# A change to a kernel

A Trainium2 kernel in Tile. Each change is traced through the code before it is run; then its result is given, and at the end why.

## The kernel

This version passes the check below.

~~~python
from contextlib import ExitStack
import concourse.bass as bass
import concourse.tile as tile
from concourse import mybir
from concourse.masks import make_identity
from concourse._compat import with_exitstack
F32 = mybir.dt.float32
AF = mybir.ActivationFunctionType
ALU = mybir.AluOpType
PSUM = bass.MemoryType.PSUM
DRAM = bass.MemoryType.DRAM
P = 128
EPS = 1e-5
@with_exitstack
def triangle_then_gated_row_kernel(ctx: ExitStack, tc: tile.TileContext, a: dict, out: bass.AP):
    nc = tc.nc
    x = a["x"].rearrange("b i j c -> (b i) j c")
    y = out.rearrange("b i j c -> (b i) j c")
    N, _, C = x.shape
    H = a["L0_conv_Wl"].shape[1]
    assert C == P and H == P and N % P == 0
    NB = N // P
    G = 64
    NG = N // G
    XR = 8
    KEEP = 2
    RG = 4
    A = 14
    cpool = ctx.enter_context(tc.tile_pool(name="const", bufs=1))
    dpool = ctx.enter_context(tc.tile_pool(name="scratch", bufs=1, space=DRAM))
    lr_d = dpool.tile([H, N, N, 2], F32, name="lr_d")
    core_d = dpool.tile([N, H, N], F32, name="core_d")
    rstd_d = dpool.tile([N, N], F32, name="rstd_d")
    def seq(ins):
        return tc.keep_in_program_order(ins)
    def const(shape, name):
        return cpool.tile(shape, F32, tag=name, name=name)
    def load(dst, src, queue=nc.sync):
        seq(queue.dma_start(out=dst, in_=src))
    def column(name, queue=nc.sync):
        t = const([P, 1], "col_" + name)
        load(t, a[name].rearrange("(p o) -> p o", o=1), queue)
        return t
    def matrix(name):
        t = const([P, P], "mat_" + name)
        load(t, a[name])
        return t
    chunks = [(kb, ig, c) for kb in range(NB) for ig in range(NG) for c in range(G // XR)]
    kept = {(NB - 1, ig): None for ig in range(NG - KEEP, NG)}
    end2 = ctx.enter_context(ExitStack())
    with ExitStack() as ctx2:
        lrp = ctx2.enter_context(tc.tile_pool(name="lr", bufs=2))
        inp = ctx2.enter_context(tc.tile_pool(name="p2in", bufs=3))
        loaded2 = {}
        def load_h(h):
            if h < H:
                t = inp.tile([P, NB, N, 2], F32, tag="lrh", name="lrh")
                src = lr_d[h].rearrange("(b p) i s -> p b (i s)", p=P)
                i1 = 2 * G * (NG - KEEP)
                dst = t.rearrange("p b i s -> p b (i s)")
                seq(nc.sync.dma_start(out=dst[:, :NB - 1], in_=src[:, :NB - 1]))
                seq(nc.sync.dma_start(out=dst[:, NB - 1, :i1], in_=src[:, NB - 1, :i1]))
                loaded2[h] = t
        with tc.tile_pool(name="p1x", bufs=6, side="right") as xp, \
             tc.tile_pool(name="p1w", bufs=3, side="right") as wp, \
             tc.tile_pool(name="p1s", bufs=5, side="right") as sp, \
             tc.tile_pool(name="p1t", bufs=2, space=PSUM) as tps, \
             tc.tile_pool(name="p1p", bufs=3, space=PSUM) as pps:
            NQ = XR // 4
            AHEAD = NQ + 4
            HS = H // 8
            loaded, normed = {}, {}
            lr, full = {}, []
            def load_chunk(n, queue=nc.sync):
                if n < len(chunks):
                    kb, ig, c = chunks[n]
                    i0 = ig * G + c * XR
                    xt = xp.tile([P, XR, C], F32, tag="xt", name="xt")
                    seq(queue.dma_start(
                        out=xt, in_=x[i0:i0 + XR, kb * P:(kb + 1) * P, :].rearrange("i k c -> k i c")
                    ))
                    loaded[n] = xt
            for n in range(2):
                load_chunk(n)
            stage = lrp.tile([P, H, G, 2], F32, tag="lr", name="stage").rearrange("p h i s -> p (h i s)")
            wst, wcat = stage[:, 0:4 * H], stage[:, 4 * H:8 * H]
            bst, bcat = stage[0:1, 8 * H:12 * H], stage[0:1, 12 * H:16 * H]
            m1, d = stage[:, 16 * H:17 * H], stage[:, 17 * H:17 * H + 1]
            sides = ("l", "r", "lg", "rg")
            for n, w in enumerate(sides):
                load(wst[:, n * H:(n + 1) * H], a["L0_conv_W" + w], nc.scalar)
            g0, b0 = column("L0_conv_norm_g", nc.scalar), column("L0_conv_norm_b", nc.scalar)
            for n, b in enumerate(sides):
                load(bst[:, n * H:(n + 1) * H], a["L0_conv_b" + b].rearrange("(o h) -> o h", o=1), nc.scalar)
            for n in range(2, 6):
                load_chunk(n, nc.scalar)
            ident = const([P, P], "ident")
            make_identity(nc, ident)
            avg = const([P, P], "avg")
            seq(nc.vector.memset(avg, 1.0 / P))
            mhalf = const([P, 16], "mhalf")
            seq(nc.vector.memset(mhalf, -0.5))
            warm = const([P, 1], "warm")
            seq(nc.scalar.activation(warm, mhalf[:, 0:1], AF.Sigmoid))
            wz = const([P, 4 * H], "wz")
            p1 = pps.tile([P, 2, 4 * H], F32, tag="pr", name="p1")
            def fold():
                for t, st in ((wcat, wst), (bcat, bst)):
                    for g in range(2):
                        seq(nc.vector.tensor_copy(
                            t[:, g * 2 * H:(g + 1) * 2 * H].rearrange("p (h s) -> p s h", s=2),
                            st[:, g * 2 * H:(g + 1) * 2 * H].rearrange("p (s h) -> p s h", s=2),
                        ))
                seq(nc.vector.tensor_sub(d, b0, g0))
                seq(nc.vector.tensor_scalar(m1, avg, d, None, ALU.mult))
                seq(nc.tensor.matmul(p1[:, 0], lhsT=m1, rhs=wcat, start=True, stop=False))
                seq(nc.tensor.matmul(p1[:, 0], lhsT=avg[0:1, :], rhs=bcat, start=False, stop=True))
            def weights():
                seq(nc.vector.scalar_tensor_tensor(wz, wcat, g0, p1[:, 0], ALU.mult, ALU.add))
            wc = const([P, C], "wc")
            bz = const([P, 1], "bz")
            later = []
            def after(kind, name):
                shape, view = ([P, 1], "(p o) -> p o") if kind == "col" else ([P, P], None)
                t = const(shape, kind + "_" + name)
                later.append((t, a[name].rearrange(view, o=1) if view else a[name]))
                return t
            go, bo = after("col", "L0_conv_onorm_g"), after("col", "L0_conv_onorm_b")
            wout0, bout0 = after("mat", "L0_conv_Wout"), after("col", "L0_conv_bout")
            wg0, bg0 = after("mat", "L0_conv_Wg"), after("col", "L0_conv_bg")
            wleft, bleft = after("mat", "L1_conv_W_left"), after("col", "L1_conv_b_left")
            weq, beq = after("mat", "L1_conv_W_eq"), after("col", "L1_conv_b_eq")
            wright, bright = after("mat", "L1_conv_W_right"), after("col", "L1_conv_b_right")
            wgate, bgate = after("mat", "L1_conv_W_gate"), after("col", "L1_conv_b_gate")
            wout1, bout1 = after("mat", "L1_conv_W_out"), after("col", "L1_conv_b_out")
            lns, lnb = const([P, C], "lns"), const([P, C], "lnb")
            later.append((lns, a["L1_conv_ln_scale"].partition_broadcast(P)))
            later.append((lnb, a["L1_conv_ln_bias"].partition_broadcast(P)))
            def late_weights():
                ps = tps.tile([P, 4, P], F32, tag="pt", name="pw")
                m2 = wp.tile([P, 4, C], F32, tag="z", name="m2")[:, 0]
                seq(nc.vector.tensor_scalar(m2, avg, go, -1.0, ALU.mult, ALU.mult))
                seq(nc.tensor.matmul(ps[:, 0], lhsT=m2, rhs=wout0, start=True, stop=True))
                seq(nc.vector.scalar_tensor_tensor(wc, wout0, go, ps[:, 0], ALU.mult, ALU.add))
                seq(nc.tensor.matmul(ps[:, 1, 0:1], lhsT=wout0, rhs=bo, start=True, stop=True))
                seq(nc.vector.tensor_add(bz, ps[:, 1, 0:1], bout0))
                seq(nc.vector.tensor_add(wleft, wleft, weq))
                seq(nc.vector.tensor_add(bleft, bleft, beq))
                for n, (w, b) in enumerate(((wleft, bleft), (wgate, bgate), (wright, bright))):
                    p4 = ps[:, 2, n:n + 1]
                    seq(nc.tensor.matmul(p4, lhsT=w, rhs=bout1, start=True, stop=True))
                    seq(nc.vector.tensor_sub(b, b, p4))
                seq(nc.vector.tensor_scalar(bright, bright, float(N), None, ALU.mult))
                seq(nc.vector.tensor_scalar(lns, lns, -1.0, None, ALU.mult))
            def stats(n, q, half):
                if q == 0 and half == 0:
                    normed[n] = [sp.tile(s, F32, tag=t, name=t) for t, s in
                                 (("st", [P, XR, 6]), ("mv", [P, XR, 2]), ("rs", [P, XR]), ("sh", [P, XR]))]
                st, mv, rs, sh = normed[n]
                r0 = 4 * q + 2 * half
                for r in range(r0, r0 + 2):
                    seq(nc.vector.bn_stats(st[:, r, :], loaded[n][:, r, :]))
                for r in range(r0, r0 + 2):
                    seq(nc.vector.bn_aggr(mv[:, r, :], st[:, r, :]))
            def powers(n, q):
                if q == NQ - 1:
                    _, mv, rs, sh = normed[n]
                    seq(nc.gpsimd.tensor_scalar(rs, mv[:, :, 1], EPS, 1.0, ALU.add, ALU.mult))
                    seq(nc.gpsimd.tensor_tensor(rs, rs, mhalf[:, :XR], ALU.pow))
                    seq(nc.gpsimd.tensor_tensor(sh, mv[:, :, 0], rs, ALU.mult))
                    seq(nc.gpsimd.tensor_scalar(sh, sh, -1.0, 1.0, ALU.mult, ALU.add))
            def scale(n, q):
                xt, (_, _, rs, sh) = loaded[n], normed[n]
                z = wp.tile([P, 4, C], F32, tag="z", name="z")
                for r in range(4):
                    rr = 4 * q + r
                    seq(nc.gpsimd.tensor_scalar(
                        z[:, r, :], xt[:, rr, :], rs[:, rr:rr + 1], sh[:, rr:rr + 1], ALU.mult, ALU.add
                    ))
                return z
            def front(z):
                pt = tps.tile([P, 4, P], F32, tag="pt", name="pt")
                for r in range(4):
                    seq(nc.tensor.transpose(pt[:, r, :], z[:, r, :], ident))
                zt = wp.tile([P, 4, P], F32, tag="zt", name="zt")
                seq(nc.scalar.copy(zt, pt))
                return zt
            def store_slice():
                if full:
                    kb, ig, hs, t = full.pop(0)
                    seq(nc.sync.dma_start(
                        out=lr_d[hs:hs + HS, kb * P:(kb + 1) * P, ig * G:(ig + 1) * G, :].rearrange(
                            "h k i s -> k h (i s)"),
                        in_=t[:, hs:hs + HS].rearrange("k h i s -> k h (i s)"),
                    ))
            def back(n, q, zt, half):
                kb, ig, c = chunks[n]
                if c == 0 and q == 0 and half == 0:
                    lr[kb, ig] = lrp.tile([P, H, G, 2], F32, tag="lr", name="lr")
                t = lr[kb, ig]
                pr = pps.tile([P, 2, 4 * H], F32, tag="pr", name="pr")
                for r in range(2):
                    seq(nc.tensor.matmul(pr[:, r, :], lhsT=zt[:, 2 * half + r, :], rhs=wz, start=True, stop=True))
                sg = wp.tile([P, 2, 2 * H], F32, tag="sg", name="sg")
                seq(nc.scalar.activation(sg, pr[:, :, 2 * H:], AF.Sigmoid))
                i0 = c * XR + 4 * q + 2 * half
                seq(nc.vector.tensor_tensor(
                    t[:, :, i0:i0 + 2, :],
                    pr[:, :, :2 * H].rearrange("k i (h s) -> k h i s", s=2),
                    sg.rearrange("k i (h s) -> k h i s", s=2),
                    ALU.mult,
                ))
                if c == G // XR - 1 and q == NQ - 1 and half == 1:
                    if (kb, ig) in kept:
                        kept[kb, ig] = t
                    else:
                        full.extend((kb, ig, hs, t) for hs in range(0, H, HS))
            steps = [(n, q) for n in range(len(chunks)) for q in range(NQ)]
            zs = {}
            for k in range(AHEAD):
                for half in range(2):
                    stats(*steps[k], half)
                if k == 1:
                    fold()
                if k == 2:
                    weights()
                if k < AHEAD - 1:
                    powers(*steps[k])
                if k == 1:
                    zs = {j: scale(*steps[j]) for j in range(2)}
                    zt = front(zs.pop(0))
            for k, (n, q) in enumerate(steps):
                ahead = None
                if k + 2 < len(steps):
                    zs[k + 2] = scale(*steps[k + 2])
                if k + AHEAD - 1 < len(steps):
                    powers(*steps[k + AHEAD - 1])
                for half in range(2):
                    back(n, q, zt, half)
                    if half == 0 and k + 1 < len(steps):
                        ahead = front(zs.pop(k + 1))
                    if k + AHEAD < len(steps):
                        stats(*steps[k + AHEAD], half)
                zt = ahead
                if q == NQ - 1:
                    del loaded[n], normed[n]
                    load_chunk(n + 6)
                store_slice()
                if k == 4:
                    for t, src in later:
                        load(t, src)
                if k == 20:
                    late_weights()
                if k == len(steps) - 2 * G // 4 + 16:
                    assert not full
                    for h in range(3):
                        load_h(h)
        rrp, spool, rp = (end2.enter_context(tc.tile_pool(name=n, bufs=b, side="right", reuse_waits="tile"))
                     for n, b in (("p2r", 2), ("stats", 1), ("rstd", 2)))
        with tc.tile_pool(name="p2out", bufs=2, side="right", reuse_waits="tile") as op, \
             tc.tile_pool(name="p2sq", bufs=1, side="right", reuse_waits="tile") as qp, \
             tc.tile_pool(name="p2ps", bufs=2, space=PSUM, reuse_waits="tile") as ps:
            csum = spool.tile([P, NB, N], F32, name="csum")
            csq = spool.tile([P, NB, N], F32, name="csq")
            seq(nc.vector.memset(csum, 0.0))
            seq(nc.vector.memset(csq, 0.0))
            right = {}
            def fill(h):
                if h < H:
                    t = loaded2[h]
                    rr = right[h] = rrp.tile([P, NB, N], F32, tag="rr", name="rr")
                    i1 = G * (NG - KEEP)
                    seq(nc.gpsimd.tensor_copy(rr[:, :NB - 1], t[:, :NB - 1, :, 1]))
                    seq(nc.gpsimd.tensor_copy(rr[:, NB - 1, :i1], t[:, NB - 1, :i1, 1]))
                    for (kb, ig), lrt in kept.items():
                        i = slice(ig * G, (ig + 1) * G)
                        seq(nc.gpsimd.tensor_copy(t[:, kb, i, 0], lrt[:, h, :, 0]))
                        seq(nc.gpsimd.tensor_copy(rr[:, kb, i], lrt[:, h, :, 1]))
            fill(0)
            for h in range(H):
                fill(h + 1)
                t, rr = loaded2.pop(h), right.pop(h)
                pc = ps.tile([P, NB, 512], F32, tag="pc", name="pc")
                for kb in range(NB):
                    for ib in range(NB):
                        seq(nc.tensor.matmul(
                            pc[:, ib, :N], lhsT=t[:, kb, ib * P:(ib + 1) * P, 0], rhs=rr[:, kb],
                            start=(kb == 0), stop=(kb == NB - 1),
                        ))
                ct = op.tile([P, NB, N], F32, tag="ct", name="ct")
                seq(nc.scalar.copy(ct, pc[:, :, :N]))
                sq = qp.tile([P, NB, N], F32, tag="sq", name="sq")
                seq(nc.scalar.activation(sq, ct, AF.Square))
                seq(nc.vector.tensor_add(csum, csum, ct))
                seq(nc.vector.tensor_add(csq, csq, sq))
                load_h(h + 3)
                queue = nc.sync if h < H - 3 else nc.scalar
                seq(queue.dma_start(out=core_d[:, h, :].rearrange("(b p) j -> p b j", p=P), in_=ct))
    with ExitStack() as ctx3:
        def pool(name, bufs, **kw):
            return ctx3.enter_context(tc.tile_pool(name=name, bufs=bufs, reuse_waits="tile", **kw))
        xip, fp, inp, op = pool("p3x", 4), pool("p3f", A + 4), pool("p3in", 3), pool("p3out", 3)
        wp, lp, sp = pool("p3w", 4), pool("p3l", 7), pool("p3s", 4)
        ps, ps2 = pool("p3ps", 4, space=PSUM), pool("p3ps2", 4, space=PSUM)
        def bank(name):
            return ps.tile([P, 512], F32, tag="bank", name=name)
        def work(name, pool=wp):
            return pool.tile([P, N], F32, tag=name, name=name)
        cols = [slice(b * P, (b + 1) * P) for b in range(NB)]
        lnsb = lns.unsqueeze(1).to_broadcast([P, NB, C])
        lnbb = lnb.unsqueeze(1).to_broadcast([P, NB, C])
        rows, yts, pair, quad, xin, cin = {}, {}, {}, {}, {}, {}
        def load_x(i0):
            if i0 < N:
                xt = xin[i0] = xip.tile([P, RG, NB, C], F32, tag="xt", name="xt")
                seq(nc.sync.dma_start(out=xt, in_=x[i0:i0 + RG].rearrange("i (b p) c -> p i b c", p=P)))
        def load_core(i0):
            if i0 < N:
                ct = inp.tile([P, RG, N], F32, tag="ct", name="ct")
                seq(nc.sync.dma_start(out=ct, in_=core_d[i0:i0 + RG].rearrange("i h j -> h i j")))
                rt = inp.tile([P, RG, N], F32, tag="rt", name="rt")
                seq(nc.sync.dma_start(
                    out=rt.rearrange("p i j -> p (i j)"),
                    in_=rstd_d[i0:i0 + RG].rearrange("i j -> (i j)").partition_broadcast(P),
                ))
                cin[i0] = ct, rt
        def rstd():
            def temp(tag, bufs):
                return rp.tile([P, N], F32, tag=tag, name=tag, bufs=bufs)
            w = [(temp("ve", NB), temp("r", NB)) for _ in range(NB)]
            for b, (ve, r) in enumerate(w):
                m = temp("m", 2)
                seq(nc.vector.scalar_tensor_tensor(m, csum[:, b], 1.0 / (H * H), csum[:, b], ALU.mult, ALU.mult))
                seq(nc.vector.scalar_tensor_tensor(ve, csq[:, b], 1.0 / H, m, ALU.mult, ALU.subtract))
                seq(nc.vector.tensor_scalar(ve, ve, 0.0, EPS, ALU.max, ALU.add))
                seq(nc.scalar.activation(r, ve, AF.Sqrt))
            for b, (ve, r) in enumerate(w):
                m = temp("m", 2)
                seq(nc.vector.reciprocal(m, r))
                seq(nc.vector.tensor_mul(r, m, m))
                seq(nc.vector.scalar_tensor_tensor(r, r, -0.5, ve, ALU.mult, ALU.mult))
                seq(nc.vector.scalar_tensor_tensor(r, r, 1.5, m, ALU.add, ALU.mult))
                seq(nc.gpsimd.dma_start(out=rstd_d[b * P:(b + 1) * P, :], in_=r))
        D = 10
        def front(f):
            r = rows.get(f - 2)
            if r:
                pg = bank("pg")
                seq(nc.tensor.matmul(pg[:, :N], lhsT=wg0, rhs=r["xT"], start=True, stop=True))
                gT = r["gT"] = work("gT", fp)
                seq(nc.scalar.activation(gT, pg[:, :N], AF.Sigmoid, bias=bg0))
            if f < N:
                if f % RG == 0:
                    load_x(f + 4 * RG)
                pxt = bank("pxt")
                for b, s in enumerate(cols):
                    seq(nc.tensor.transpose(pxt[:, s], xin[f // RG * RG][:, f % RG, b, :], ident))
                xT = work("xT", fp)
                seq(nc.scalar.copy(xT, pxt[:, :N]))
                rows[f] = {"xT": xT}
        def right_sums(m):
            q = quad[m]
            pq = bank("pq")
            seq(nc.tensor.matmul(pq[:, :4], lhsT=wright, rhs=q["tot"], start=True, stop=True))
            q["rsum"] = sp.tile([P, 4], F32, tag="rsum", name="rsum")
            seq(nc.vector.tensor_scalar(q["rsum"], pq[:, :4], bright, None, ALU.add))
        def scale_core(i):
            ct, rt = cin[i // RG * RG]
            cs = rows[i]["cs"] = work("cs")
            seq(nc.gpsimd.tensor_tensor(cs, ct[:, i % RG], rt[:, i % RG], ALU.mult))
        def layer0(i):
            r = rows[i]
            m, n = divmod(i, 4)
            if n == 0:
                quad[m] = {"tot": sp.tile([P, 4], F32, tag="tot", name="tot")}
            pr = bank("pr")
            seq(nc.tensor.matmul(pr[:, :N], lhsT=wc, rhs=r["cs"], start=True, stop=True))
            seq(nc.vector.scalar_tensor_tensor(pr[:, :N], pr[:, :N], bz, r["gT"], ALU.add, ALU.mult))
            x1T = r["x1T"] = work("x1T", lp)
            seq(nc.vector.scalar_tensor_tensor(
                x1T, pr[:, :N], bout1, r["xT"], ALU.add, ALU.add, accum_out=quad[m]["tot"][:, n:n + 1]
            ))
        def out_matrix(i):
            wo = rows[i]["wo"] = wp.tile([P, C], F32, tag="wo", name="wo")
            m, n = divmod(i, 4)
            seq(nc.scalar.activation(wo, wout1, AF.Copy, scale=quad[m]["rsum"][:, n:n + 1]))
        def gated_left(i):
            r = rows[i]
            pg2, pl = bank("pg2"), bank("pl")
            seq(nc.tensor.matmul(pg2[:, :N], lhsT=wgate, rhs=r["x1T"], start=True, stop=True))
            seq(nc.tensor.matmul(pl[:, :N], lhsT=wleft, rhs=r["x1T"], start=True, stop=True))
            g2 = work("g2")
            seq(nc.scalar.activation(g2, pg2[:, :N], AF.Sigmoid, bias=bgate))
            u = r["u"] = work("u", lp)
            seq(nc.vector.scalar_tensor_tensor(u, pl[:, :N], bleft, g2, ALU.add, ALU.mult))
        def layer1(i, py):
            r = rows[i]
            r["py"] = py
            for s in cols:
                seq(nc.tensor.matmul(py[:, s], lhsT=r["u"][:, s], rhs=r["wo"], start=True, stop=False))
                seq(nc.tensor.matmul(
                    py[:, s], lhsT=r["x1T"][:, s], rhs=ident, start=False, stop=True, is_transpose=True
                ))
        def stats1(i):
            py = rows[i]["py"]
            m, n = divmod(i, 2)
            if n == 0:
                pair[m] = [sp.tile(s, F32, tag=k, name=k) for k, s in
                           (("mv", [P, 2, NB, 2]), ("rs", [P, 2, NB]), ("nm", [P, 2, NB]))]
            mv, rs, nm = pair[m]
            st = sp.tile([P, NB, 6], F32, tag="st", name="st")
            for b in range(NB):
                seq(nc.vector.bn_stats(st[:, b, :], py[:, cols[b]]))
            for b in range(NB):
                seq(nc.vector.bn_aggr(mv[:, n, b, :], st[:, b, :]))
            if n == 1:
                seq(nc.gpsimd.tensor_scalar(rs, mv[:, :, :, 1], EPS, 1.0, ALU.add, ALU.mult))
                seq(nc.gpsimd.tensor_tensor(
                    rs, rs, mhalf[:, :2 * NB].rearrange("p (a b) -> p a b", b=NB), ALU.pow
                ))
                seq(nc.gpsimd.tensor_tensor(nm, mv[:, :, :, 0], rs, ALU.mult))
                seq(nc.gpsimd.tensor_scalar(rs, rs, -1.0, 0.0, ALU.mult, ALU.add))
        def norm1(i):
            m, n = divmod(i, 2)
            mv, rs, nm = pair[m]
            py = rows[i]["py"]
            for b, s in enumerate(cols):
                seq(nc.scalar.activation(
                    py[:, s], py[:, s], AF.Identity, bias=nm[:, n, b:b + 1], scale=rs[:, n, b:b + 1]
                ))
        def last(i):
            i0, n = i // RG * RG, i % RG
            if n == 0:
                yts[i] = op.tile([P, RG, NB, C], F32, tag="yt", name="yt")
            yt = yts[i0][:, n]
            py = rows.pop(i)["py"]
            seq(nc.vector.tensor_tensor(yt, py[:, :N].rearrange("p (b c) -> p b c", b=NB), lnsb, ALU.mult))
            seq(nc.gpsimd.tensor_tensor(yt, yt, lnbb, ALU.add))
        def store(i0):
            seq(nc.sync.dma_start(out=y[i0:i0 + RG].rearrange("i (b p) c -> p i b c", p=P), in_=yts.pop(i0)))
        for i0 in range(0, 4 * RG, RG):
            load_x(i0)
        f = 0
        for t in range(N + 3):
            while f < min(N + 2, t + max(2, A - t // 3)):
                if f == 6:
                    rstd()
                    load_core(0)
                    load_core(RG)
                front(f)
                f += 1
            if t % RG == 0:
                load_core(t + 2 * RG)
            if t < N:
                scale_core(t)
            if t >= D:
                last(t - D)
            if t >= 6 and (t - 6) % 4 == 0:
                right_sums((t - 6) // 4)
            if 2 <= t < N + 2:
                layer0(t - 2)
            if t >= 6:
                out_matrix(t - 6)
            if t >= 3:
                gated_left(t - 3)
            if t >= 7:
                layer1(t - 7, ps2.tile([P, 512], F32, tag="py", name="py"))
                stats1(t - 7)
            if t >= 9:
                norm1(t - 9)
            if t >= D and (t - D) % RG == RG - 1:
                store(t - D - RG + 1)
        for i in range(N - 3, N):
            out_matrix(i)
        for i in range(N - 4, N):
            layer1(i, ps2.tile([P, 512], F32, tag="py", name="py") if i == N - 4 else bank("py"))
        last(N - 7)
        for i in range(N - 4, N):
            stats1(i)
            if i < N - 2:
                norm1(i - 2)
                last(i - 2)
        for i in range(N - 4, N):
            norm1(i)
            last(i)
            if i == N - 4:
                store(N - 8)
            seq(nc.sync.dma_start(
                out=y[i].rearrange("(b p) c -> p b c", p=P), in_=yts[N - RG][:, i % RG]
            ))
_INS = [
    "x",
    "L0_conv_norm_g", "L0_conv_norm_b", "L0_conv_Wl", "L0_conv_bl", "L0_conv_Wlg", "L0_conv_blg",
    "L0_conv_Wr", "L0_conv_br", "L0_conv_Wrg", "L0_conv_brg", "L0_conv_onorm_g", "L0_conv_onorm_b",
    "L0_conv_Wout", "L0_conv_bout", "L0_conv_Wg", "L0_conv_bg",
    "L1_conv_W_left", "L1_conv_b_left", "L1_conv_W_right", "L1_conv_b_right", "L1_conv_W_gate",
    "L1_conv_b_gate", "L1_conv_W_eq", "L1_conv_b_eq", "L1_conv_W_out", "L1_conv_b_out",
    "L1_conv_ln_scale", "L1_conv_ln_bias",
]
def kernel(**inputs):
    import numpy as np
    import concourse.bacc as bacc
    from concourse.bass_utils import run_bass_kernel_spmd
    nc = bacc.Bacc("TRN2", target_bir_lowering=False, num_devices=1)
    arrays, aps = {}, {}
    for name in _INS:
        v = np.ascontiguousarray(inputs[name])
        arrays[f"in_{name}_dram"] = v
        aps[name] = nc.dram_tensor(f"in_{name}_dram", v.shape, mybir.dt.from_np(v.dtype), kind="ExternalInput").ap()
    out = nc.dram_tensor("out_0_dram", inputs["x"].shape, F32, kind="ExternalOutput").ap()
    with tile.TileContext(nc, schedule_with_timeline_sim=True) as tc:
        triangle_then_gated_row_kernel(tc, aps, out)
    r = run_bass_kernel_spmd(nc, [arrays], core_ids=[0])
    return r.results[0]["out_0_dram"]
~~~

## The check

Each version is built for the chip and then run in the instruction-level simulator with its race detector on. The run must end, and the outputs must be finite and agree with the reference within bounds. A version can fail by a data race, a semaphore race, a deadlock, NaN or inf, wrong values, a read of memory that it has not written, or a refusal by the build. The simulator fills memory that was never written with NaN and refuses most reads of bytes that still belong to an earlier tile. Tile gives a tile its slot at its first write; tiles of one tag take their slots in the order in which the code first writes them, while other ready work may be reordered; a deadlock over slots is found when the kernel is built.

## Change 1, to the kernel above

~~~diff
--- before.py
+++ after.py
@@ -26,11 +26,14 @@
     KEEP = 2
     RG = 4
     A = 14
+    TR = 24
     cpool = ctx.enter_context(tc.tile_pool(name="const", bufs=1))
     dpool = ctx.enter_context(tc.tile_pool(name="scratch", bufs=1, space=DRAM))
     lr_d = dpool.tile([H, N, N, 2], F32, name="lr_d")
     core_d = dpool.tile([N, H, N], F32, name="core_d")
     rstd_d = dpool.tile([N, N], F32, name="rstd_d")
+    xt_d = dpool.tile([C, N, NB, P], F32, name="xt_d")
+    nd_d = dpool.tile([N, N], F32, name="nd_d")
     def seq(ins):
         return tc.keep_in_program_order(ins)
     def const(shape, name):
@@ -62,8 +65,10 @@
                 seq(nc.sync.dma_start(out=dst[:, NB - 1, :i1], in_=src[:, NB - 1, :i1]))
                 loaded2[h] = t
         with tc.tile_pool(name="p1x", bufs=6, side="right") as xp, \
-             tc.tile_pool(name="p1w", bufs=3, side="right") as wp, \
+             tc.tile_pool(name="p1w", bufs=2, side="right") as wp, \
              tc.tile_pool(name="p1s", bufs=5, side="right") as sp, \
+             tc.tile_pool(name="p1z", bufs=4, side="right") as ztp, \
+             tc.tile_pool(name="p1d", bufs=2, side="right") as dp, \
              tc.tile_pool(name="p1t", bufs=2, space=PSUM) as tps, \
              tc.tile_pool(name="p1p", bufs=3, space=PSUM) as pps:
             NQ = XR // 4
@@ -155,8 +160,8 @@
             def stats(n, q, half):
                 if q == 0 and half == 0:
                     normed[n] = [sp.tile(s, F32, tag=t, name=t) for t, s in
-                                 (("st", [P, XR, 6]), ("mv", [P, XR, 2]), ("rs", [P, XR]), ("sh", [P, XR]))]
-                st, mv, rs, sh = normed[n]
+                                 (("st", [P, XR, 6]), ("mv", [P, XR, 2]), ("rs", [P, XR]), ("sd", [P, XR]))]
+                st, mv, _, _ = normed[n]
                 r0 = 4 * q + 2 * half
                 for r in range(r0, r0 + 2):
                     seq(nc.vector.bn_stats(st[:, r, :], loaded[n][:, r, :]))
@@ -164,27 +169,39 @@
                     seq(nc.vector.bn_aggr(mv[:, r, :], st[:, r, :]))
             def powers(n, q):
                 if q == NQ - 1:
-                    _, mv, rs, sh = normed[n]
-                    seq(nc.gpsimd.tensor_scalar(rs, mv[:, :, 1], EPS, 1.0, ALU.add, ALU.mult))
-                    seq(nc.gpsimd.tensor_tensor(rs, rs, mhalf[:, :XR], ALU.pow))
-                    seq(nc.gpsimd.tensor_tensor(sh, mv[:, :, 0], rs, ALU.mult))
-                    seq(nc.gpsimd.tensor_scalar(sh, sh, -1.0, 1.0, ALU.mult, ALU.add))
-            def scale(n, q):
-                xt, (_, _, rs, sh) = loaded[n], normed[n]
+                    _, mv, rs, sd = normed[n]
+                    kb, ig, c = chunks[n]
+                    if c == 0:
+                        nds[kb, ig] = dp.tile([P, G], F32, tag="nd", name="nd")
+                    nd = nds[kb, ig][:, c * XR:(c + 1) * XR]
+                    seq(nc.gpsimd.tensor_scalar(sd, mv[:, :, 1], EPS, 1.0, ALU.add, ALU.mult))
+                    seq(nc.gpsimd.tensor_tensor(rs, sd, mhalf[:, :XR], ALU.pow))
+                    seq(nc.gpsimd.tensor_tensor(sd, sd, rs, ALU.mult))
+                    seq(nc.gpsimd.tensor_tensor(nd, mv[:, :, 0], sd, ALU.subtract))
+            def shift(n, q):
+                kb, ig, c = chunks[n]
                 z = wp.tile([P, 4, C], F32, tag="z", name="z")
                 for r in range(4):
                     rr = 4 * q + r
-                    seq(nc.gpsimd.tensor_scalar(
-                        z[:, r, :], xt[:, rr, :], rs[:, rr:rr + 1], sh[:, rr:rr + 1], ALU.mult, ALU.add
-                    ))
+                    nd = nds[kb, ig][:, c * XR + rr:c * XR + rr + 1]
+                    seq(nc.gpsimd.tensor_scalar(z[:, r, :], loaded[n][:, rr, :], nd, None, ALU.subtract))
                 return z
-            def front(z):
+            def front(n, q, z):
                 pt = tps.tile([P, 4, P], F32, tag="pt", name="pt")
                 for r in range(4):
                     seq(nc.tensor.transpose(pt[:, r, :], z[:, r, :], ident))
-                zt = wp.tile([P, 4, P], F32, tag="zt", name="zt")
+                zt = zts[n, q] = ztp.tile([P, 4, P], F32, tag="zt", name="zt")
                 seq(nc.scalar.copy(zt, pt))
-                return zt
+            def store_zt(n, q):
+                kb, ig, c = chunks[n]
+                i0 = ig * G + c * XR + 4 * q
+                seq(nc.sync.dma_start(out=xt_d[:, i0:i0 + 4, kb, :], in_=zts.pop((n, q))))
+            def store_nd(kb, ig):
+                pt = tps.tile([P, 4, P], F32, tag="pt", name="pt")
+                seq(nc.tensor.transpose(pt[:G, 0], nds.pop((kb, ig)), ident))
+                ndt = dp.tile([G, P], F32, tag="ndt", name="ndt")
+                seq(nc.scalar.copy(ndt, pt[:G, 0]))
+                seq(nc.sync.dma_start(out=nd_d[ig * G:(ig + 1) * G, kb * P:(kb + 1) * P], in_=ndt))
             def store_slice():
                 if full:
                     kb, ig, hs, t = full.pop(0)
@@ -193,23 +210,28 @@
                             "h k i s -> k h (i s)"),
                         in_=t[:, hs:hs + HS].rearrange("k h i s -> k h (i s)"),
                     ))
-            def back(n, q, zt, half):
+            def back(n, q, half):
                 kb, ig, c = chunks[n]
                 if c == 0 and q == 0 and half == 0:
                     lr[kb, ig] = lrp.tile([P, H, G, 2], F32, tag="lr", name="lr")
                 t = lr[kb, ig]
                 pr = pps.tile([P, 2, 4 * H], F32, tag="pr", name="pr")
                 for r in range(2):
-                    seq(nc.tensor.matmul(pr[:, r, :], lhsT=zt[:, 2 * half + r, :], rhs=wz, start=True, stop=True))
+                    seq(nc.tensor.matmul(
+                        pr[:, r, :], lhsT=zts[n, q][:, 2 * half + r, :], rhs=wz, start=True, stop=True
+                    ))
                 sg = wp.tile([P, 2, 2 * H], F32, tag="sg", name="sg")
-                seq(nc.scalar.activation(sg, pr[:, :, 2 * H:], AF.Sigmoid))
-                i0 = c * XR + 4 * q + 2 * half
-                seq(nc.vector.tensor_tensor(
-                    t[:, :, i0:i0 + 2, :],
-                    pr[:, :, :2 * H].rearrange("k i (h s) -> k h i s", s=2),
-                    sg.rearrange("k i (h s) -> k h i s", s=2),
-                    ALU.mult,
-                ))
+                for r in range(2):
+                    rr = 4 * q + 2 * half + r
+                    rs = normed[n][2][:, rr:rr + 1]
+                    seq(nc.scalar.activation(sg[:, r], pr[:, r, 2 * H:], AF.Sigmoid, scale=rs))
+                    seq(nc.vector.scalar_tensor_tensor(
+                        t[:, :, c * XR + rr, :],
+                        pr[:, r, :2 * H].rearrange("k (h s) -> k h s", s=2),
+                        rs,
+                        sg[:, r].rearrange("k (h s) -> k h s", s=2),
+                        ALU.mult, ALU.mult,
+                    ))
                 if c == G // XR - 1 and q == NQ - 1 and half == 1:
                     if (kb, ig) in kept:
                         kept[kb, ig] = t
@@ -217,6 +239,7 @@
                         full.extend((kb, ig, hs, t) for hs in range(0, H, HS))
             steps = [(n, q) for n in range(len(chunks)) for q in range(NQ)]
             zs = {}
+            nds, zts = {}, {}
             for k in range(AHEAD):
                 for half in range(2):
                     stats(*steps[k], half)
@@ -227,24 +250,25 @@
                 if k < AHEAD - 1:
                     powers(*steps[k])
                 if k == 1:
-                    zs = {j: scale(*steps[j]) for j in range(2)}
-                    zt = front(zs.pop(0))
+                    zs = {j: shift(*steps[j]) for j in range(2)}
+                    front(*steps[0], zs.pop(0))
             for k, (n, q) in enumerate(steps):
-                ahead = None
                 if k + 2 < len(steps):
-                    zs[k + 2] = scale(*steps[k + 2])
+                    zs[k + 2] = shift(*steps[k + 2])
                 if k + AHEAD - 1 < len(steps):
                     powers(*steps[k + AHEAD - 1])
                 for half in range(2):
-                    back(n, q, zt, half)
+                    back(n, q, half)
                     if half == 0 and k + 1 < len(steps):
-                        ahead = front(zs.pop(k + 1))
+                        front(*steps[k + 1], zs.pop(k + 1))
                     if k + AHEAD < len(steps):
                         stats(*steps[k + AHEAD], half)
-                zt = ahead
                 if q == NQ - 1:
                     del loaded[n], normed[n]
                     load_chunk(n + 6)
+                    if chunks[n][2] == G // XR - 1:
+                        store_nd(*chunks[n][:2])
+                store_zt(n, q)
                 store_slice()
                 if k == 4:
                     for t, src in later:
@@ -299,7 +323,7 @@
     with ExitStack() as ctx3:
         def pool(name, bufs, **kw):
             return ctx3.enter_context(tc.tile_pool(name=name, bufs=bufs, reuse_waits="tile", **kw))
-        xip, fp, inp, op = pool("p3x", 4), pool("p3f", A + 4), pool("p3in", 3), pool("p3out", 3)
+        xp, fp, inp, op = pool("p3x", 8), pool("p3f", A + 4), pool("p3in", 3), pool("p3out", 3)
         wp, lp, sp = pool("p3w", 4), pool("p3l", 7), pool("p3s", 4)
         ps, ps2 = pool("p3ps", 4, space=PSUM), pool("p3ps2", 4, space=PSUM)
         def bank(name):
@@ -309,11 +333,26 @@
         cols = [slice(b * P, (b + 1) * P) for b in range(NB)]
         lnsb = lns.unsqueeze(1).to_broadcast([P, NB, C])
         lnbb = lnb.unsqueeze(1).to_broadcast([P, NB, C])
-        rows, yts, pair, quad, xin, cin = {}, {}, {}, {}, {}, {}
+        rows, yts, pair, quad, xin, xts, cin = {}, {}, {}, {}, {}, {}, {}
         def load_x(i0):
-            if i0 < N:
-                xt = xin[i0] = xip.tile([P, RG, NB, C], F32, tag="xt", name="xt")
-                seq(nc.sync.dma_start(out=xt, in_=x[i0:i0 + RG].rearrange("i (b p) c -> p i b c", p=P)))
+            if i0 < TR:
+                xt = xin[i0] = xp.tile([P, RG, N], F32, tag="xt", name="xn")
+                seq(nc.sync.dma_start(
+                    out=xt.rearrange("p i (b c) -> p i b c", b=NB),
+                    in_=x[i0:i0 + RG].rearrange("i (b p) c -> p i b c", p=P),
+                ))
+            elif i0 < N:
+                xt = xts[i0] = xp.tile([P, RG, N], F32, tag="xt", name="xt")
+                seq(nc.sync.dma_start(
+                    out=xt.rearrange("p i j -> p (i j)"),
+                    in_=nd_d[i0:i0 + RG].rearrange("i j -> (i j)").partition_broadcast(P),
+                ))
+        def add_x(i0):
+            if TR <= i0 < N:
+                seq(nc.gpsimd.dma_start(
+                    out=xts[i0].rearrange("p i j -> p (i j)"),
+                    in_=xt_d[:, i0:i0 + RG].rearrange("c i b k -> c (i b k)"), accum_op=ALU.add,
+                ))
         def load_core(i0):
             if i0 < N:
                 ct = inp.tile([P, RG, N], F32, tag="ct", name="ct")
@@ -350,13 +389,17 @@
                 gT = r["gT"] = work("gT", fp)
                 seq(nc.scalar.activation(gT, pg[:, :N], AF.Sigmoid, bias=bg0))
             if f < N:
-                if f % RG == 0:
+                i0, n = f // RG * RG, f % RG
+                if n == 0:
                     load_x(f + 4 * RG)
-                pxt = bank("pxt")
-                for b, s in enumerate(cols):
-                    seq(nc.tensor.transpose(pxt[:, s], xin[f // RG * RG][:, f % RG, b, :], ident))
-                xT = work("xT", fp)
-                seq(nc.scalar.copy(xT, pxt[:, :N]))
+                    if f < TR:
+                        xts[f] = xp.tile([P, RG, N], F32, tag="xt", name="xt")
+                xT = xts[i0][:, n]
+                if f < TR:
+                    pxt = bank("pxt")
+                    for s in cols:
+                        seq(nc.tensor.transpose(pxt[:, s], xin[i0][:, n, s], ident))
+                    seq(nc.scalar.copy(xT, pxt[:, :N]))
                 rows[f] = {"xT": xT}
         def right_sums(m):
             q = quad[m]
@@ -440,7 +483,7 @@
             seq(nc.sync.dma_start(out=y[i0:i0 + RG].rearrange("i (b p) c -> p i b c", p=P), in_=yts.pop(i0)))
         for i0 in range(0, 4 * RG, RG):
             load_x(i0)
-        f = 0
+        f, added = 0, TR
         for t in range(N + 3):
             while f < min(N + 2, t + max(2, A - t // 3)):
                 if f == 6:
@@ -451,6 +494,9 @@
                 f += 1
             if t % RG == 0:
                 load_core(t + 2 * RG)
+            if added <= f + 8:
+                add_x(added)
+                added += RG
             if t < N:
                 scale_core(t)
             if t >= D:
~~~

### Trace

1. Hunks in order.
   - New constant `TR = 24`, DRAM tiles `xt_d` [C, N, NB, P] and `nd_d` [N, N].
   - Phase 1 pools: `p1w` goes from 3 to 2 bufs, with new `p1z` (4, tag `zt`) and `p1d` (2, tags `nd`, `ndt`).
   - `stats`/`powers`: tile `sh` becomes `sd`, and `nd` = mean - std is kept per 64-column block.
   - `scale` becomes `shift` (z = x - nd). `front` files its output in `zts`.
   - `store_zt` and `store_nd` are new. `back` applies `rs` after the matmul.
   - Phase 3: pool `p3x` has 8 bufs under one tag `xt`, shared by untransposed tiles (`xn`) and transposed tiles (`xt`). `load_x` splits at TR, `add_x` accumulates by DMA, and `front` copies into a slice of a four-row tile instead of its own `fp` tile.
   - The main loop gains `added`.

2. Algebra. `sd` is var+EPS, `rs` its -0.5 power, and `sd*rs` the standard deviation s. `nd` = mean - s, so z = x - mean + s and z*rs = (x-mean)*rs + 1, the old z. The matmul by `wz` is linear, so `scale=rs` in the sigmoid and the `rs` scalar in `scalar_tensor_tensor` restore the old values. Later, z + nd = x. The values agree.

3. Lifetime of `rs`. It is now read in `back`, at step k itself. At k = 2n, `stats` opens chunk n+3, so chunks n to n+3 are live: four of five `p1s` bufs. `del normed[n]` comes after both halves of q = 1. This closes.

4. Does `z` with 2 bufs suffice? At step k, `shift` writes z(k+2) while z(k+1) waits for its transpose; z(k) was read by the transposes of step k-1. At k = 20, `m2` follows `front` of step 21, so it and z(22) are the live two. The next z needs either the `m2` matmul or the transpose of z(22), and neither depends on the new z. No cycle.

5. `nd` and `ndt`. Block B+1 opens `nd` in `powers` at step 12 of block B, since `powers` runs five steps ahead and acts at q = 1. Block B is popped at its step 15. Two slots hold them, and all 64 columns are written before `store_nd`. The transpose takes [128, 64] in and gives `pt[:G, 0]` = [64, 128], one 512-byte run of a bank. `nd_d[ig*G.., kb*P..]` receives row i, column k, as `load_x` reads it.

6. `zt` and `xt_d`. `front` at step k writes zt(k+1), while `store_zt(k)` reads zt(k). The fourth-older store must finish, and its queue depends on no later zt. `xt_d[:, i0:i0+4, kb, :]` over all chunks covers every i and kb. The later accumulating DMA reads what these wrote, and Tile tracks those dependencies.

7. Space. In phase 1, `p1w` was 3*6144 = 18432 bytes. Now `p1w` 2*4096 + `p1z` 4*2048 + `p1d` 2*(256+512) = 17920. That is smaller. In phase 3 with N = 256 as an example, 4*4096 + 18*2048 = 53248 becomes 8*4096 + 18*1024 = 51200. Smaller as well. PSUM tags and bufs are unchanged.

8. Accumulating DMA. It is issued on `nc.gpsimd`, which the Trainium skill's DMA page names as the engine for accumulate. No dtype changes. Its destination was written by the broadcast load of the same tile, so Tile puts a wait between them.

9. Slots of tag `xt` in phase 3: do 8 suffice for first writes in code order?
   - Before the loop, `load_x(0)`, (4), (8), (12) write xn0, xn4, xn8, xn12. Live 4.
   - f = 0: `load_x(16)` writes xn16, then the scalar copy first writes xt0. Live 6.
   - f = 4: xn0 is free after the transposes of rows 0 to 3. xn20 and xt4 enter. Live 7.
   - f = 8: xn4 is free. x24 (the `nd_d` broadcast) and xt8 enter. Live 8.
   - f = 12: xn8 is free, live 7. `load_x(28)` takes that slot with x28, live 8. Then `xts[12]` needs a slot for its first write.

   The live eight are xn12, xn16, xn20, xt0, xt4, xt8, x24, x28.

10. Which of those can be freed before the copy of row 12? xn12 is last read by row 15's transposes, and xn16 and xn20 later still. x24 and x28 are needed for rows 24 and up. xt0 is the earliest candidate. Its readers are the gate matmuls of rows 0 to 3 and `layer0(0..3)` through `r["xT"]`. `layer0(3)` runs at t = 5.

11. Where does f = 12 fall? The bound is `t + max(2, A - t // 3)` with A = 14. At t = 0 it is 14, so fronts 0 to 13 are all issued at t = 0. At t = 1 it is 15, giving front(14). Nothing of `layer0` precedes t = 2, so the copy of row 12 precedes every `layer0`.

12. Could the copy merely wait while other engines pass it? All these instructions go through `seq`, so each engine keeps program order. front(14) issues on TensorE `matmul(pg, lhsT=wg0, rhs=rows[12]["xT"])`, and that operand is the slice whose copy is waiting. TensorE stops there. The matmuls `lhsT=wc, rhs=r["cs"]` of `layer0(0)` to `layer0(3)` come later on TensorE, and the VectorE reads that release xt0 need their result `pr`. The chain is: copy(12) waits for xt0; xt0 waits for `layer0(3)`; that waits for TensorE; TensorE waits for copy(12).

13. Does the old code close this? There `xT` came from `fp` with A + 4 = 18 slots, one per row, apart from the four x tiles. Rows 0 to 17 could be transposed before any `xT` was released. The new pool gives both kinds 8 slots in all. The cycle needs no timing and does not depend on N beyond N >= 128.

14. Remaining loop code. At t = 0, f = 14 and `added` = 24 > 22, so `add_x(24)` waits until t = 2, where f = 16. Row 24 is fronted afterwards, so its order is sound, but this place lies beyond the cycle.

15. Forecast: the arithmetic, layouts and phase 1 buffers hold. The ninth live tile of tag `xt` at row 12 makes a cycle over slots on every schedule that keeps each engine's program order. It should be met while the kernel is built, before any value is computed.

Verdict before the run: it deadlocks (chance of passing: 4 in 100).

### Result

The version deadlocked.

~~~text
DeadlockException: Deadlock detected!
Tile xt_16219 (needed by I-16224, InstTensorCopy from kernel.py::402) is waiting for a slot of tag 'xt' (without tag= or offset=, a tile's tag is its name) of pool 'p3x' (bufs=8); all of that tag's slots are held by xn_16055, xn_16057, xn_16092, xt_16059, xt_16094, xt_16178, xt_16180, xt_16217.
Tile cs_16300 (needed by I-16301, InstTensorTensor from kernel.py::413) is waiting for a slot of tag 'cs' (without tag= or offset=, a tile's tag is its name) of pool 'p3w' (bufs=4); all of that tag's slots are held by cs_16238, cs_16249, cs_16261, cs_16269.
If the tiles on a line above must be live at the same time, raise bufs= for their tag or give some of them another tag.
  line 557, in kernel: with tile.TileContext(nc, schedule_with_timeline_sim=True) as tc:
~~~

## Trying a fix

Steps 9 to 12 found this fault. The message's eight holders are three `xn` tiles, xn12, xn16 and xn20, and five `xt` tiles; `xt_16219` is `xts[12]`, needed by the `InstTensorCopy`. The second line, `cs_16300` with `bufs=4`, is the same stall seen from `scale_core`.

~~~diff
--- before.py
+++ after.py
@@ -337,5 +337,5 @@
         def load_x(i0):
             if i0 < TR:
-                xt = xin[i0] = xp.tile([P, RG, N], F32, tag="xt", name="xn")
+                xt = xin[i0] = xp.tile([P, RG, N], F32, tag="xn", name="xn", bufs=4)
                 seq(nc.sync.dma_start(
                     out=xt.rearrange("p i (b c) -> p i b c", b=NB),
~~~

Tag `xt` now first writes xt0, xt4, x24, xt8, x28, xt12, x32, xt16 without waiting. The ninth, x36, is a load issued at t = 4 that waits for `layer0(3)` at t = 5, which needs no later load. The copy into xt20 at t = 10 follows `layer0(7)`. Four `xn` slots match the old x pool. At N = 256 this adds 16384 bytes, which should fit. The accumulating DMA's first run is the remaining risk. Chance of passing: 84 in 100.

The patched version was refused by the build.

~~~text
ValueError: Not enough space for pool "p3l" with 21 kb per partition, max_allocated=0 in MemoryType.SB. There was 2.375 kb per partition left
  Pool allocated at kernel.py:325
  line 558, in kernel: triangle_then_gated_row_kernel(tc, aps, out)
~~~

### A second try, on top of the first

The first cause stands, but its patch fell short on space. `p3l` holds 14 tiles of 4*N bytes, so its 21 kb gives N = 384. A four-row tile takes 6 kb: with twelve, `p3x` takes 72, `p3f` 27, `p3in` 36, `p3out` 18 and `p3w` 14 kb, 167 in all, which left 2.375. Eight tiles in `p3x` leave room for `p3l` and `p3s`. So the slots must stay at eight, and each ninth live tile must be avoided by order. `A = 14` runs row 12's copy before `layer0(3)` releases xt0 at t = 5. Row 12 must come at t = 6 or later: the bound at t = 5, `5 + A - 1`, may be at most 12, so A is 8. The separate tag goes.

~~~diff
--- before.py
+++ after.py
@@ -26,5 +26,5 @@
     KEEP = 2
     RG = 4
-    A = 14
+    A = 8
     TR = 24
     cpool = ctx.enter_context(tc.tile_pool(name="const", bufs=1))
@@ -337,5 +337,5 @@
         def load_x(i0):
             if i0 < TR:
-                xt = xin[i0] = xp.tile([P, RG, N], F32, tag="xn", name="xn", bufs=4)
+                xt = xin[i0] = xp.tile([P, RG, N], F32, tag="xt", name="xn")
                 seq(nc.sync.dma_start(
                     out=xt.rearrange("p i (b c) -> p i b c", b=NB),
~~~

Row 12 now comes at t = 7 as the twelfth first write, after the releases of xn0, xn4, xn8 and xt0. Row 16, at t = 13, needs six releases and has them, with xn12 and xt4. Row 20, at t = 19, needs eight and has nine. Later at most six or seven tiles are live. `p3f` shrinks to 18 kb, so space holds. The remaining risk is the accumulating DMA, which has not yet run. Chance of passing: 88 in 100.

The patched version passed the check.

The run confirms the order that `A = 8` gives and that phase 3 fits; the version was not run on a chip. The patch cures the fault and gives up look-ahead: 8 fronts at t = 0, not 14. "So the slots must stay at eight" is reckoned at `A = 14` and is no general limit: `A = 12` with nine slots needs the same 167 kb through `p3l`. "Row 12 must come at t = 6 or later" is stricter than needed: the copy's wait for `layer0(3)` closes a cycle only if something that `layer0(3)` needs depends on the copy or stands, on its engine, behind the copy or behind an instruction that needs it. The first try's sum took N = 256, a size not printed; N = 384 adds 24 kb. The first try also placed x36 wrongly: `load_x(36)` is issued by `front(20)`, at t = 10 with `A = 14`, after `layer0(3)`; the load at t = 4 is x32.

## Why change 1 failed

By the check's text, a tile takes its slot at its first write, and tiles of one tag do so in code order. A first write must therefore not wait for a reader that itself depends on that write, through data, slots or the order that `keep_in_program_order` keeps on an engine. The first kernel gave each row's `xT` one of 18 `fp` slots, apart from `xip`.

Space sets the second limit: pools open together share one partition's bytes, so a slot more for one is room less for the next.

On a chip. The build stops while the instructions are being ordered, so no program exists and nothing reaches a chip.

The trace in hindsight. The forecast was right. Steps 9 to 12 decided it, and their counts hold. The passing patched version keeps the phase 1 rework, the shared tag and `add_x`. Step 7 took N = 256 as its example. At N = 384 its two phase 3 pools go from 78 to 75 kb, still smaller, but the patched version does not test that sum, since `A = 8` brings it to 66. The times in step 14 belong to `A = 14`: in the patched version `add_x(24)` comes at t = 11.

To carry over. When a change moves per-row tiles into grouped tiles that share a tag with the prefetched loads, count the live tiles at each first write through the run-ahead. Then check whether, for every one of the live tiles, the reader that frees it depends on the waiting write, directly or because an engine's kept order places it, or something it needs, behind that write or behind an instruction that needs it. Before adding slots, sum the pools at the size that is run.
